# A change to a kernel

A Trainium2 kernel in raw Bass. Each change is traced through the code before it is run; then its result is given, and at the end why.

## The inputs

From the reference program:

~~~python
kernel_name = 'mk_gnn_ffn_d2_gnn_r16_41ebc5'
~~~

The reference program's inputs, by name, type and shape:

~~~text
x: float32 [6250, 256]
src: int32 [100000]
dst: int32 [100000]
edge_weight: float32 [100000]
L0_gnn_weight_l: float32 [256, 256]
L0_gnn_bias_l: float32 [256]
L0_gnn_weight_r: float32 [256, 256]
L0_gnn_bias_r: float32 [256]
L0_ffn_Wr: float32 [256, 8]
L0_ffn_br: float32 [8]
L0_ffn_W1: float32 [8, 256, 256]
L0_ffn_b1: float32 [8, 256]
L0_ffn_g1: float32 [8, 256]
L0_ffn_be1: float32 [8, 256]
L0_ffn_m1: float32 [8, 256]
L0_ffn_v1: float32 [8, 256]
L0_ffn_W2: float32 [8, 256, 256]
L0_ffn_b2: float32 [8, 256]
L0_ffn_g2: float32 [8, 256]
L0_ffn_be2: float32 [8, 256]
L0_ffn_m2: float32 [8, 256]
L0_ffn_v2: float32 [8, 256]
L0_ffn_Wo: float32 [8, 256, 256]
L0_ffn_bo: float32 [8, 256]
L1_gnn_weight: float32 [256, 256]
L1_gnn_bias: float32 [256]
L1_ffn_router_w: float32 [32, 256]
L1_ffn_router_b: float32 [32]
L1_ffn_W1: float32 [32, 256, 64]
L1_ffn_b1: float32 [32, 64]
L1_ffn_W2: float32 [32, 64, 256]
L1_ffn_b2: float32 [32, 256]
~~~

## The kernel

This version passes the check below. Parts that the changes do not touch are left out, as marked.

~~~python
from contextlib import ExitStack, contextmanager
import numpy as np
import concourse.bass as bass
from concourse import mybir
F32 = mybir.dt.float32
F32R = mybir.dt.float32r
BF16 = mybir.dt.bfloat16
I32 = mybir.dt.int32
U32 = mybir.dt.uint32
ALU = mybir.AluOpType
ACT = mybir.ActivationFunctionType
AX = mybir.AxisListType
P = 128
N_NODES = 6250
D = 256
F = D // P
# ... lines 17 to 21 left out
GT = 7
# ... lines 23 to 44 left out
def build(nc, x, src, dst, wgt, wl, wr, bl, br, gw, gbr, w1, b1, g1, be1, m1, v1,
          w2, b2, g2, be2, m2, v2, wo, bo, lw, lb, rw, rb, mw1, mb1, mw2, mb2, out):
    ctx = ExitStack()
    with ctx:
# ... lines 49 to 51 left out
        def sem(name):
            if lent[0]:
                return lent[0].pop(0)
            return ctx.enter_context(nc.semaphore(name))
        @contextmanager
        def borrowed(handles):
            lent[0] = list(handles)
            yield
            lent[0] = None
# ... lines 61 to 63 left out
        ident = sb("ident", [P, P])
# ... lines 65 to 73 left out
        bank = [ctx.enter_context(nc.psum_tensor(f"bank{i}", [P, 512], F32)) for i in range(8)]
        acc = sb("acc", [P, GT, D])
        part = sb("part", [P, GT, D])
        xn = sb("xn", [P, GT, D])
# ... lines 78 to 88 left out
        class LN:
            def __init__(s, n):
# ... lines 91 to 95 left out
                s.xn = sem(f"{n}_xn")
                s.tr = sem(f"{n}_tr")
                s.xt = sem(f"{n}_xt")
# ... lines 99 to 109 left out
        def ln_newton(dve, g, s):
# ... lines 111 to 121 left out
            dve.wait_ge(s.tr, g * GT)
        def ln_normalise(s, acc, xn, tiles):
            for k in tiles:
                nc.vector.tensor_scalar(xn[:, k, :], acc[:, k, :], mv[:, k, 0:1], rstd[:, k:k + 1],
                                        ALU.subtract, ALU.mult).then_inc(s.xn, 1)
        def ln_vector(dve, g, s, acc=acc, xn=xn):
# ... lines 128 to 130 left out
            ln_normalise(s, acc, xn, range(GT))
        def ln_root(act, g, s):
            act.wait_ge(s.var, g + 1)
            act.wait_ge(s.xn, g * GT)
            nc.scalar.activation(rstd[:, :], ve[:, :], ACT.Sqrt).then_inc(s.sd, 1)
        def ln_transpose(pe, g, s, xn=xn):
            for k in range(GT):
                pe.wait_ge(s.xn, g * GT + k + 1)
                pe.wait_ge(s.xt, g * GT + (k - 1 if k >= 2 else 0))
                for f in range(F):
                    last = nc.tensor.transpose(bank[k % 2][:, f * P:(f + 1) * P],
                                               xn[:, k, f * P:(f + 1) * P], ident[:, :])
                last.then_inc(s.tr, 1)
        def transposed(k):
            return bank[k % 2][:, 0:D].rearrange("p (f t) -> p f t", f=F)
        with ExitStack() as c1:
            def sb1(name, shape, dt=F32):
                return c1.enter_context(nc.sbuf_tensor(name, shape, dt))
            s_const = sem("s_const")
            s_zero = sem("s_zero")
            s_ezero = sem("s_ezero")
            s_eload = sem("s_eload")
            s_econv = sem("s_econv")
            s_etr = sem("s_etr")
            s_ecol = sem("s_ecol")
            s_w1 = sem("s_w1")
            s_bsum = sem("s_bsum")
            s_xin = [sem(f"s_xin{b}") for b in range(2)]
            s_mm = sem("s_mm")
            s_hcopy = sem("s_hcopy")
            s_hst = sem("s_hst")
            s_add1 = sem("s_add1")
            s_add2 = sem("s_add2")
            s_bst = sem("s_bst")
            s_idx = sem("s_idx")
            s_win = sem("s_win")
            s_winb = sem("s_winb")
            s_far = sem("s_far")
            s_farsum = sem("s_farsum")
            ln1 = LN("ln1")
            with ExitStack() as cc, nc.Block() as block:
                erow_i = sb1("erow_i", [TR, 3, GT, P], I32)
# ... lines 173 to 179 stand in the diff
                xb = (acc, part)
                idx_p = sb1("idx_p", [P, 1], I32)
                iota_i = sb1("iota_i", [P, SPAN], I32)
                rel_n = sb1("rel_n", [P, EDGE_TILES])
                node_i = sb1("node_i", [P, EDGE_TILES], I32)
                win_f = sb1("win_f", [1, EGROUPS])
                ones = sb1("ones", [P, P])
                far = sb1("far", [P, EDGE_TILES])
                far_n = sb1("far_n", [P, 3])
                outside = sb1("outside", [P, EDGE_TILES])
                far_all = sb1("far_all", [P, 1])
                @block.gpsimd
                def _(pool):
                    nc.gpsimd.memset(ident[:, :], 0.0).then_inc(s_idx, 1)
                    nc.gpsimd.memset(lower[:, :], 1.0).then_inc(s_idx, 1)
                    pool.wait_ge(s_idx, 2)
                    nc.gpsimd.affine_select(out=ident[:, :], in_=ident[:, :], compare_op=ALU.not_equal,
                                            fill=1.0, base=0, pattern=[[-1, P]],
                                            channel_multiplier=1).then_inc(s_const, 1)
                    nc.gpsimd.affine_select(out=lower[:, :], in_=lower[:, :], compare_op=ALU.is_gt,
                                            fill=0.0, base=0, pattern=[[-1, P]],
                                            channel_multiplier=1).then_inc(s_const, 1)
                    nc.gpsimd.iota(idx_p[:, :], pattern=[[0, 1]], base=ROWS,
                                   channel_multiplier=1).then_inc(s_const, 1)
                    nc.gpsimd.iota(iota_i[:, :], pattern=[[1, SPAN]], base=0,
                                   channel_multiplier=0).then_inc(s_const, 1)
                    first = node_i[:, :].rearrange("p (t j) -> p t j", t=NTILES)
                    nc.gpsimd.iota(first[:, :, 0:REACH], pattern=[[P, NTILES], [0, REACH]], base=-P,
                                   channel_multiplier=0).then_inc(s_const, 1)
                    nc.gpsimd.iota(first[:, :, REACH:], pattern=[[P, NTILES], [0, EDGE_TILES // NTILES - REACH]],
                                   base=0, channel_multiplier=0).then_inc(s_const, 1)
# ... lines 211 to 213 left out
                def _(sp):
                    for n, a in enumerate((src, dst, wgt)):
                        to = erow_i[:, n] if n < 2 else erow_i[:, n].bitcast(F32)
                        sp.dma_start(to, a.rearrange("(j r p) -> r j p", r=TR, p=P)).then_inc(s_eload, 16)
                    sp.dma_start(win_i[:, :], dst.rearrange("(g e) -> e g", e=U * P)[0:1, :],
                                 allow_slow_non_contiguous=True).then_inc(s_win, 16)
                    sp.dma_start(wlr[:, :, 0, :], wl.rearrange("(f p) d -> p f d", p=P)).then_inc(s_w1, 16)
                    sp.dma_start(wlr[:, :, 1, :], wr.rearrange("(f p) d -> p f d", p=P)).then_inc(s_w1, 16)
                    sp.dma_start(biases[:, 0, :], bl.partition_broadcast(P)).then_inc(s_w1, 16)
                    sp.dma_start(biases[:, 1, :], br.partition_broadcast(P)).then_inc(s_w1, 16)
                    sp.dma_start(xb[0][:, :, :], node_rows(x, 0)).then_inc(s_xin[0], 16)
                    def group(g, b, last=False):
                        if not last:
                            wait_apart(sp, s_add1, g * GT)
                            sp.dma_start(xb[1 - b][:, :, :], node_rows(x, g + 1)).then_inc(s_xin[1 - b], 16)
                        wait_apart(sp, s_hcopy, g * GT + GT)
                        sp.dma_start(node_rows(h_tab[0], g), hbuf[:, :, :]).then_inc(s_hst, 16)
                        wait_apart(sp, s_add2, g + 1)
                        sp.dma_start(node_rows(acc_tab[0][0], g), base[:, :, :]).then_inc(s_bst, 16)
                    with sp.Fori(0, GROUPS // 2) as i:
                        group(i * 2, 0)
                        group(i * 2 + 1, 1)
                    group(GROUPS - 1, 0, last=True)
                    sp.wait_ge(s_hst, 16 * GROUPS)
                    sp.wait_ge(s_bst, 16 * GROUPS)
                    sp.wait_ge(s_ezero, 16 * (5 * (TABLES[0] - 1) + 2))
                @block.scalar
                def _(act):
                    act.wait_ge(s_zero, 1)
                    act.dma_start(acc_tab[0][0][ROWS:TABLE_ROWS, :], zeros[:, 0:D]).then_inc(s_ezero, 16)
                    for u in range(1, TABLES[0]):
                        flat = acc_tab[0][u].rearrange("(p r) d -> p (r d)", p=P)
                        for c in range(5):
                            act.dma_start(flat[:, c * 2560:(c + 1) * 2560], zeros[:, :]).then_inc(s_ezero, 16)
                    act.dma_start(h_tab[0][ROWS:H_ROWS, :], zeros[0:SPAN, 0:D]).then_inc(s_ezero, 16)
                    for n, col in enumerate((src_f, dst_f, wgt_f)):
                        for j in range(GT):
                            act.wait_ge(s_etr, n * GT + j + 1)
                            nc.scalar.activation(col[:, j * TR:(j + 1) * TR],
                                                 bank[(n * GT + j) % 2][:, 0:TR], ACT.Copy).then_inc(s_ecol, 1)
                    def group(g, last=False):
# ... lines 255 to 261 stand in the diff
                        act.wait_ge(s_hst, g * 16)
                        for k in range(GT):
# ... lines 264 to 269 stand in the diff
                    group(GROUPS - 1, last=True)
                @block.tensor
                def _(pe):
                    pe.wait_ge(s_const, 1)
                    for n in range(3):
                        for j in range(GT):
                            i = n * GT + j
                            if n < 2:
                                pe.wait_ge(s_econv, n + 1)
                                rows = erow_f[:, n, j, :]
                            else:
                                pe.wait_ge(s_eload, 48)
                                rows = erow_i[:, 2, j, :].bitcast(F32)
                            if i >= 2:
                                pe.wait_ge(s_ecol, i - 1)
                            nc.tensor.transpose(bank[i % 2][:, 0:TR], rows,
                                                ident[0:TR, 0:TR]).then_inc(s_etr, 1)
                    pe.wait_ge(s_const, 7)
                    pe.wait_ge(s_winb, 2)
                    nc.tensor.matmul(bank[7][:, 0:EGROUPS], ones[0:1, :], win_f[:, :],
                                     start=True, stop=True).then_inc(s_winb, 1)
                    pe.wait_ge(s_far, 9)
# ... lines 292 to 310 stand in the diff
                    dve.wait_ge(s_const, 6)
                    nc.vector.tensor_copy(dump_row[:, :], idx_p[:, :])
                    nc.vector.tensor_copy(iota_w[:, :], iota_i[:, :])
                    nc.vector.tensor_copy(rel_n[:, :], node_i[:, :]).then_inc(s_bsum, 1)
                    dve.wait_ge(s_win, 16)
                    nc.vector.tensor_copy(win_f[:, :], win_i[:, :]).then_inc(s_winb, 2)
                    dve.wait_ge(s_eload, 48)
                    for n in range(2):
                        nc.vector.tensor_copy(erow_f[:, n], erow_i[:, n]).then_inc(s_econv, 1)
                    dve.wait_ge(s_winb, 3)
                    dve.wait_ge(s_ecol, 2 * GT)
                    nc.vector.tensor_tensor(rel_f[:, :].rearrange("p (g u) -> p g u", u=U),
                                            dst_f[:, :].rearrange("p (g u) -> p g u", u=U),
                                            bank[7][:, 0:EGROUPS].unsqueeze(2).broadcast_to([P, EGROUPS, U]),
                                            ALU.subtract).then_inc(s_far, 1)
                    dve.wait_ge(s_far, 1)
                    nc.vector.tensor_scalar(far[:, :], rel_f[:, :], float(SPAN), None, ALU.is_ge).then_inc(s_far, 1)
                    dve.wait_ge(s_far, 2)
                    nc.vector.scalar_tensor_tensor(far[:, :], rel_f[:, :], 0.0, far[:, :], ALU.is_lt, ALU.add,
                                                   accum_out=far_n[:, 0:1]).then_inc(s_far, 1)
                    dve.wait_ge(s_bsum, 1)
                    nc.vector.tensor_tensor(rel_n[:, :], dst_f[:, :], rel_n[:, :], ALU.subtract).then_inc(s_far, 1)
                    dve.wait_ge(s_far, 4)
                    nc.vector.tensor_scalar(outside[:, :], rel_n[:, :], float(2 * P), None, ALU.is_ge).then_inc(s_far, 1)
                    dve.wait_ge(s_far, 5)
                    nc.vector.scalar_tensor_tensor(outside[:, :], rel_n[:, :], 0.0, outside[:, :], ALU.is_lt, ALU.add,
                                                   accum_out=far_n[:, 1:2]).then_inc(s_far, 1)
                    dve.wait_ge(s_far, 6)
                    def between(a):
                        return a[:, :].rearrange("p (t j) -> p t j", t=NTILES)[:, :, REACH:-REACH]
                    nc.vector.tensor_scalar(between(outside), between(rel_n), float(P), None, ALU.is_ge).then_inc(s_far, 1)
                    dve.wait_ge(s_far, 7)
                    nc.vector.tensor_reduce(far_n[:, 2:3], between(outside), AX.XY, ALU.add).then_inc(s_far, 1)
                    dve.wait_ge(s_far, 8)
                    nc.vector.tensor_reduce(far_all[:, :], far_n[:, :], AX.X, ALU.add).then_inc(s_far, 1)
                    dve.wait_ge(s_far, 9)
                    dve.wait_ge(s_farsum, 1)
                    nc.vector.tensor_scalar(apart[:, :], bank[6][0:1, 0:1], 1.0, None, ALU.min).then_inc(s_far, 1)
                    dve.wait_ge(s_w1, 64)
# ... lines 350 to 355 stand in the diff
                        ln_variance(dve, g, ln1)
# ... lines 357 to 362 stand in the diff
                        dve.wait_ge(s_bst, g * 16)
                        for k in range(GT):
                            dve.wait_ge(s_mm, g * GT + k + 1)
                            nc.vector.tensor_tensor(base[:, k, :], bank[4 + k % 2][:, 0:D], xb[b][:, k, :],
                                                    ALU.add).then_inc(s_add1, 1)
                        dve.wait_ge(s_add1, g * GT + GT)
                        nc.vector.tensor_tensor(base[:, :, :], base[:, :, :],
                                                biases[:, 0, :].unsqueeze(1).broadcast_to([P, GT, D]),
                                                ALU.add).then_inc(s_add2, 1)
                    scales(0, 0, 0)
                    with dve.Fori(0, GROUPS // 2) as i:
                        group(i * 2, 0, i)
                        group(i * 2 + 1, 1, i + 1)
                    group(GROUPS - 1, 0, None, last=True)
        def edge_block(layer, gather_f, scatter_f, scatter_rows):
            n = f"e{layer}"
            s_row = [sem(f"{n}_row{b}") for b in range(2)]
            s_weights = sem(f"{n}_weights")
            s_count = sem(f"{n}_count")
            s_stage = sem(f"{n}_stage")
            s_gather = [[sem(f"{n}_gather{b}{u}") for u in range(U)] for b in range(2)]
            s_sum = sem(f"{n}_sum")
            s_copy = sem(f"{n}_copy")
            s_scatter = [sem(f"{n}_scatter{u}") for u in range(U)]
            s_zero = sem(f"{n}_zero")
            s_clear = sem(f"{n}_clear")
            with ExitStack() as c2, nc.Block() as block:
                def sb2(name, shape, dt=F32):
                    return c2.enter_context(nc.sbuf_tensor(f"{n}_{name}", shape, dt))
                zeros = sb2("zeros", [P, 2560])
                row = [sb2(f"row{b}", [P, U * P], I32) for b in range(2)]
                wmat = sb2("wmat", [P, 2, U, P])
                junk = sb2("junk", [P, U, P])
                count = sb2("count", [P, 2, U])
                t_idx = sb2("t_idx", [P, U])
                gidx = [sb2(f"gidx{b}", [P, U], I32) for b in range(2)]
                sidx = [sb2(f"sidx{b}", [P, U], I32) for b in range(2)]
                got = sb2("got", [P, 2, U, D])
# ... lines 401 to 517 left out
                def _(act):
                    with act.If(act.value_load(apart[:, :], min_val=0, max_val=1) == 1):
                        def body(i):
                            for b in range(2):
                                g = i * 2 + b
                                for u in range(U):
# ... lines 524 to 526 left out
                                    nc.scalar.activation(summed[:, b, u, :], bank[b * U + u][:, 0:D],
                                                         ACT.Copy).then_inc(s_copy, 1)
                        pairs_of(act, body)
        pair0 = [sem(f"pair0_{j}") for j in range(25)]
        with borrowed(pair0), ExitStack() as c2, nc.Block() as block:
# ... lines 532 to 665 left out
            def _(act):
                with act.If(act.value_load(apart[:, :], min_val=0, max_val=1) == 0):
                    def mix_copy(g, b):
                        act.wait_ge(s_mix, g + 1)
                        nc.scalar.activation(mix[b][:, :], bank[b][0:SPAN, :], ACT.Copy).then_inc(s_mixc, 1)
                    def sum_copy(g, b, early=False):
                        for u in range(U):
# ... lines 673 to 675 left out
                            nc.scalar.activation(summed[:, b, u, :], bank[2 + u][:, 0:D], ACT.Copy).then_inc(s_copy, 1)
# ... lines 677 to 689 left out
        with borrowed(pair0):
# ... lines 691 to 711 left out
        with ExitStack() as c3, nc.Block() as block:
# ... lines 713 to 730 left out
            s_xlo = sem("f_xlo")
            s_mm = [sem(f"f_mm{i}") for i in range(3)]
# ... lines 733 to 824 left out
            def _(act):
                act.wait_ge(s_bn, 1)
                nc.scalar.activation(scl[:, :, :, :], bnt[:, :, :, :], ACT.Sqrt).then_inc(s_bnroot, 1)
                for i in range(NPIECE):
                    act.wait_ge(s_wraw[i % 3], i // 3 * 16 + 16)
                    nc.scalar.activation(whi[i // EXPERTS0][:, i % EXPERTS0], raw[i % 3], ACT.Copy).then_inc(s_whi, 1)
                act.wait_ge(s_bn, 10)
                def operand(g):
                    act.wait_ge(s_xlo, g * GT)
                    for k in range(GT):
                        act.wait_ge(ln3.tr, g * GT + k + 1)
                        nc.scalar.activation(xraw[:, :, k * P:(k + 1) * P], transposed(k), ACT.Copy).then_inc(ln3.xt, 1)
                def upper_parts(g):
                    act.wait_ge(s_mm[0], g * (NS * F))
                    for k in range(GT):
                        act.wait_ge(ln3.xt, g * GT + k + 1)
                        nc.scalar.activation(xhi[:, :, k * P:(k + 1) * P], xraw[:, :, k * P:(k + 1) * P],
                                             ACT.Copy).then_inc(s_xhi, 1)
# ... lines 843 to 845 left out
                def gates(g):
                    for k in range(GT):
                        act.wait_ge(s_gtr, g * GT + k + 1)
                        act.wait_ge(s_gbo, g * GT)
                        nc.scalar.activation(gateT[:, k * P:(k + 1) * P], bank[k % 2][0:EXPERTS0, 0:P],
                                             ACT.Copy).then_inc(s_gt, 1)
                def group(g, last):
                    def relus(l, j):
                        si, e = STEPS[j]
                        n = SUBS[si][1] * P
                        for m in range(F):
                            act.wait_ge(s_mm[l], g * (NS * F) + j * F + m + 1)
# ... lines 858 to 863 left out
                        if l == 0:
                            if j >= 2:
                                act.wait_ge(s_mm[1], g * (NS * F) + (j - 1) * F)
                        else:
                            if j:
                                act.wait_ge(s_mm[2], g * OUTS + tiles_before(j))
                        nc.scalar.activation(hhi[l][j % (2 - l)][:, :, 0:n], rl[:, l, :, 0:n], ACT.Copy).then_inc(s_hi[l], 1)
# ... lines 871 to 885 left out
                    for k in range(GT):
                        act.wait_ge(ln4.tr, g * GT + k + 1)
                        nc.scalar.activation(x4[:, :, k * P:(k + 1) * P], transposed(k), ACT.Copy).then_inc(ln4.xt, 1)
# ... lines 889 to 892 left out
                    for k in range(GT):
                        act.wait_ge(s_hmm, g * GT + k + 1)
                        nc.scalar.activation(part[:, k, :], bank[2 + k % 2][:, 0:D], ACT.Copy).then_inc(s_hcopy, 1)
# ... lines 896 to 903 left out
            def _(pe):
                pe.wait_ge(s_small, 16 * 15)
                pe.wait_ge(s_wlo, NPIECE)
                def head(g, n):
                    ln_transpose(pe, g, ln3, xn)
                    pe.wait_ge(ln3.xt, g * GT + GT)
# ... lines 910 to 916 left out
                def gate_products(g):
                    for k in range(GT):
# ... lines 919 to 923 left out
                        nc.tensor.transpose(bank[k % 2][0:EXPERTS0, 0:P], gate[:, k, :], ident[:, :]).then_inc(s_gtr, 1)
# ... lines 925 to 930 left out
                def group(g, last_group):
                    pe.wait_ge(s_hcopy, g * GT)
                    pe.wait_ge(s_xhi, g * GT + GT)
                    pe.wait_ge(s_xlo, g * GT + GT)
                    def layer(l, j):
# ... lines 936 to 944 left out
                        for m in range(F):
# ... lines 946 to 951 left out
                            last.then_inc(s_mm[l], 1)
                    def output(j):
# ... lines 954 to 957 left out
                        for k in range(w):
# ... lines 959 to 967 left out
                            last.then_inc(s_mm[2], 1)
# ... lines 969 to 979 left out
                    ln_transpose(pe, g, ln4, xn4)
                    for k in range(GT):
                        pe.wait_ge(ln4.xt, g * GT + k + 1)
# ... lines 983 to 993 left out
            def _(dve):
# ... lines 995 to 997 left out
                steps = [
# ... lines 999 to 1004 left out
                    lambda: nc.vector.tensor_tensor(shf[:, :, :, :], bnp[:, :, 0], bnp[:, :, 3], ALU.subtract),
# ... lines 1006 to 1011 left out
                for i in range(NPIECE):
                    dve.wait_ge(s_whi, i + 1)
                    nc.vector.tensor_tensor(wlo[i // EXPERTS0][:, i % EXPERTS0], raw[i % 3],
                                            whi[i // EXPERTS0][:, i % EXPERTS0].bitcast(F32),
                                            ALU.subtract).then_inc(s_wlo, 1)
# ... lines 1017 to 1023 left out
                def logits(g):
                    dve.wait_ge(s_glog, g + 1)
                    base = g * 7
# ... lines 1027 to 1029 left out
                    dve.wait_ge(s_gate, base + 1)
                    nc.vector.tensor_reduce(gm[:, :], glog[:, :, :], AX.X, ALU.max).then_inc(s_gate, 1)
                    dve.wait_ge(s_gate, base + 2)
                    nc.vector.tensor_tensor(glog[:, :, :], glog[:, :, :],
                                            gm[:, :].unsqueeze(2).broadcast_to([P, GT, EXPERTS0]),
                                            ALU.subtract).then_inc(s_gate, 1)
                def lower_parts(g):
                    for k in range(GT):
                        dve.wait_ge(s_xhi, g * GT + k + 1)
                        nc.vector.tensor_tensor(xlo[:, :, k * P:(k + 1) * P], xraw[:, :, k * P:(k + 1) * P],
                                                xhi[:, :, k * P:(k + 1) * P].bitcast(F32), ALU.subtract).then_inc(s_xlo, 1)
                def gates(g):
                    base = g * 7
                    dve.wait_ge(s_gexp, g + 1)
                    nc.vector.tensor_reduce(gm[:, :], gate[:, :, :], AX.X, ALU.add).then_inc(s_gate, 1)
                    dve.wait_ge(s_gate, base + 4)
                    nc.vector.reciprocal(gm[:, :], gm[:, :]).then_inc(s_gate, 1)
                    dve.wait_ge(s_gate, base + 5)
# ... lines 1048 to 1050 left out
                    dve.wait_ge(s_gate, base + 6)
# ... lines 1052 to 1060 left out
                def group(g, last):
                    def lower_half(l, j):
                        n = SUBS[STEPS[j][0]][1] * P
                        dve.wait_ge(s_hi[l], g * NS + j + 1)
                        nc.vector.tensor_tensor(hlo[l][j % (2 - l)][:, :, 0:n], rl[:, l, :, 0:n],
                                                hhi[l][j % (2 - l)][:, :, 0:n].bitcast(F32),
                                                ALU.subtract).then_inc(s_lo[l], 1)
                    def add_out(j):
                        si, e = STEPS[j]
                        k0, w = SUBS[si]
                        for k in range(w):
                            i = tiles_before(j) + k
                            dve.wait_ge(s_mm[2], g * OUTS + i + 1)
# ... lines 1074 to 1078 left out
                    for j in range(NS + 2):
# ... lines 1080 to 1089 left out
                        if not last:
                            if j == AHEAD:
                                dve.wait_ge(ln4.xn, g * GT)
                                dve.wait_ge(tb3.used, (g + 1) * (N - 1) + N - 1)
                                ln_stats(g + 1, ln3, pre)
                            if j == AHEAD + 1:
                                ln_variance(dve, g + 1, ln3)
                            if j == AHEAD + 3:
                                ln_newton(dve, g + 1, ln3)
                                ln_normalise(ln3, pre, xn, range(0, 2))
                            if j == AHEAD + 4:
                                ln_normalise(ln3, pre, xn, range(2, 5))
                            if j == AHEAD + 5:
                                ln_normalise(ln3, pre, xn, range(5, GT))
                    if not last:
                        dve.wait_ge(ln3.xn, (g + 2) * GT)
                    dve.wait_ge(s_out, g * OUTS + OUTS)
                    dve.wait_ge(s_lo[1], g * NS + NS)
                    ln_vector(dve, g, ln4, acc, xn4)
                    dve.wait_ge(ln4.xn, g * GT + GT)
                    nc.vector.tensor_tensor(acc[:, :, :], acc[:, :, :],
                                            lbs[:, :].unsqueeze(1).broadcast_to([P, GT, D]), ALU.add).then_inc(s_base, 1)
                    if not last:
                        logits(g + 1)
                        lower_parts(g + 1)
                        gates(g + 1)
                dve.wait_ge(tb3.used, N - 1)
                ln_vector(dve, 0, ln3, pre, xn)
                logits(0)
                lower_parts(0)
                gates(0)
# ... lines 1121 to 1127 stand in the diff
            s_got = [sem(f"n1_got{r}") for r in range(RING)]
            s_gidx = sem("n1_gidx")
            s_msg = sem("n1_msg")
            s_hi = sem("n1_hi")
            s_lo = sem("n1_lo")
            s_hot = sem("n1_hot")
            s_prod = sem("n1_prod")
            s_accin = sem("n1_accin")
            s_sum = sem("n1_sum")
            s_stats = sem("n1_stats")
            s_aggr = sem("n1_aggr")
            s_var = sem("n1_var")
            s_sd = sem("n1_sd")
            s_newton = sem("n1_newton")
            s_xn = sem("n1_xn")
            s_tr = sem("n1_tr")
            s_xt = sem("n1_xt")
            s_xsplit = sem("n1_xsplit")
            s_log = sem("n1_log")
            s_pick = sem("n1_pick")
            s_oh = sem("n1_oh")
            s_ohtr = sem("n1_ohtr")
            s_oht = sem("n1_oht")
            s_wt = sem("n1_wt")
            s_wup = sem("n1_wup")
            s_wsplit = sem("n1_wsplit")
            s_sel = sem("n1_sel")
            s_selc = sem("n1_selc")
            s_h = sem("n1_h")
            s_r = sem("n1_r")
            s_used = sem("n1_used")
            s_y = sem("n1_y")
# ... lines 1160 to 1178 left out
            xnt = sb4("n1_xnt", [P, 2, F, P])
# ... lines 1180 to 1199 left out
            PIECES = ((0, GT * P, acc), (GT * P, GT * P, part), (2 * GT * P, EXPERTS1 * HID1 - 2 * GT * P, xn))
# ... lines 1201 to 1229 left out
            def _(pool):
                with pool.If(pool.value_load(apart[:, :], min_val=0, max_val=1) == 0):
                    nc.gpsimd.iota(iota_i[:, :], pattern=[[1, 2 * P]], base=0, channel_multiplier=0).then_inc(s_node, 1)
                    first = node_i[:, :].rearrange("p (t j) -> p t j", t=NTILES)
                    nc.gpsimd.iota(first[:, :, 0:REACH], pattern=[[P, NTILES], [0, REACH]], base=-P,
                                   channel_multiplier=0).then_inc(s_node, 1)
                    nc.gpsimd.iota(first[:, :, REACH:], pattern=[[P, NTILES], [0, EDGE_TILES // NTILES - REACH]],
                                   base=0, channel_multiplier=0).then_inc(s_node, 1)
                    pool.wait_ge(s_gidx, 1)
                    for s in range(EGROUPS):
                        if s == RING:
                            nc.gpsimd.iota(io_i[:, :], pattern=[[1, EXPERTS1]], base=0, channel_multiplier=0).then_inc(s_sel, 1)
# ... lines 1242 to 1244 left out
                            nc.gpsimd.affine_select(out=v, in_=v, compare_op=ALU.not_equal, fill=0.0, base=0,
# ... lines 1246 to 1281 left out
            def _(act):
                with act.If(act.value_load(apart[:, :], min_val=0, max_val=1) == 0):
                    def messages(s):
                        act.wait_ge(s_got[s % RING], (s // RING + 1) * (16 * U))
                        for u in range(U):
                            c = s * U + u
                            last = nc.scalar.activation(got[:, s % RING, u, :], got[:, s % RING, u, :], ACT.Copy,
# ... lines 1289 to 1293 left out
                        nc.scalar.activation(mhi[:, s % 2, :, :], got[:, s % RING, :, :], ACT.Copy).then_inc(s_hi, 1)
                    messages(0)
                    for s in range(SLOTS):
# ... lines 1297 to 1312 left out
                        if t is not None:
# ... lines 1314 to 1319 left out
                            nc.scalar.activation(xnt[:, t % 2, :, :], turned, ACT.Copy).then_inc(s_xt, 1)
                            if t >= 2 * GS:
                                act.wait_ge(s_h, (t // GS - 1) * PAIRS)
                            nc.scalar.activation(xnh[:, b, :, at:at + P], turned, ACT.Copy).then_inc(s_xt, 1)
                        t = tile_at(s, AT_MASK)
                        if t is not None:
# ... lines 1326 to 1329 left out
                            nc.scalar.activation(ohT[:, b, at:at + P], bank[3][0:EXPERTS1, P:2 * P], ACT.Copy)
                            nc.scalar.activation(ohTb[:, b, at:at + P], bank[3][0:EXPERTS1, P:2 * P],
                                                 ACT.Copy).then_inc(s_oht, 1)
                        if s in WEIGHT_SLOTS:
# ... lines 1334 to 1336 left out
                            nc.scalar.activation(w1h[:, :, at:at + n], raw(i), ACT.Copy).then_inc(s_wup, 1)
            @block.tensor
            def _(pe):
                with pe.If(pe.value_load(apart[:, :], min_val=0, max_val=1) == 0):
# ... lines 1341 to 1354 left out
                    def hidden(n):
# ... lines 1356 to 1362 left out
                        to = bank[n % 2][:, 0:w]
                        for f in range(F):
                            hi_w, lo_w = w1h[:, f, q * P:(q + 1) * P], w1l[:, f, q * P:(q + 1) * P]
                            hi_x, lo_x = xnh[:, g % 2, f, 0:w], xnl[:, g % 2, f, 0:w]
                            nc.tensor.matmul(to, hi_w, hi_x, start=(f == 0), stop=False)
                            nc.tensor.matmul(to, hi_w, lo_x, start=False, stop=False)
                            nc.tensor.matmul(to, lo_w, hi_x, start=False, stop=False)
                        nc.tensor.matmul(to, sel[:, q * P:(q + 1) * P], ohTb[:, g % 2, 0:w],
# ... lines 1371 to 1383 left out
                    for s in range(SLOTS):
# ... lines 1385 to 1387 left out
                        if t is not None:
                            pe.wait_ge(s_xn, t + 1)
                            pe.wait_ge(s_xt, 2 * t)
                            for f in range(F):
                                last = nc.tensor.transpose(bank[2][:, f * P:(f + 1) * P],
                                                           xnr[:, t % 2, f * P:(f + 1) * P], ident[:, :])
                            last.then_inc(s_tr, 1)
                        t = tile_at(s, AT_LOG)
                        if t is not None:
# ... lines 1397 to 1399 left out
                            for f in range(F):
                                last = nc.tensor.matmul(bank[3][:, 0:EXPERTS1], xnt[:, t % 2, f, :], rws[:, f, :],
# ... lines 1402 to 1404 left out
                        if t is not None:
                            pe.wait_ge(s_oh, t + 1)
                            nc.tensor.transpose(bank[3][0:EXPERTS1, P:2 * P], oh[:, t % 2, :], ident[:, :]).then_inc(s_ohtr, 1)
                        n = step_at(s)
                        if n is not None:
                            if n == 0:
                                pe.wait_ge(s_selc, 2)
                                pe.wait_ge(s_wsplit, 3)
# ... lines 1413 to 1417 left out
            def _(dve):
                with dve.If(dve.value_load(apart[:, :], min_val=0, max_val=1) == 0):
# ... lines 1420 to 1422 left out
                    nc.vector.tensor_tensor(rel_n[:, :], dst_f[:, :], node_i[:, :], ALU.subtract).then_inc(s_node, 1)
                    dve.wait_ge(s_node, 5)
                    def messages(s):
# ... lines 1426 to 1432 left out
                        nc.vector.tensor_tensor(mlo[:, s % 2, :, :], got[:, s % RING, :, :],
                                                mhi[:, s % 2, :, :].bitcast(F32), ALU.subtract).then_inc(s_lo, 1)
                    messages(0)
                    for s in range(SLOTS):
# ... lines 1437 to 1457 left out
                        if t is not None:
# ... lines 1459 to 1472 left out
                            nc.vector.tensor_scalar(xnr[:, t % 2, :], row(t), mean[:, t, 0:1], r,
                                                    ALU.subtract, ALU.mult).then_inc(s_xn, 1)
                        t = tile_at(s, AT_LOG)
                        if t is not None:
                            b, at = group_slot(t)
                            dve.wait_ge(s_xt, 2 * t + 2)
                            if t >= 2 * GS:
                                dve.wait_ge(s_h, (t // GS - 1) * PAIRS)
                            nc.vector.tensor_tensor(xnl[:, b, :, at:at + P], xnt[:, t % 2, :, :],
                                                    xnh[:, b, :, at:at + P].bitcast(F32), ALU.subtract).then_inc(s_xsplit, 1)
                        t = tile_at(s, AT_PICK)
                        if t is not None:
                            if t == 0:
                                dve.wait_ge(s_sel, 3)
                                nc.vector.tensor_copy(sel[:, :], sel_f[:, :]).then_inc(s_selc, 1)
                                nc.vector.tensor_copy(io_f[:, :], io_i[:, :]).then_inc(s_selc, 1)
                                dve.wait_ge(s_selc, 2)
                            dve.wait_ge(s_wt, 128)
                            dve.wait_ge(s_log, t + 1)
                            nc.vector.tensor_tensor(lg[:, :], bank[3][:, 0:EXPERTS1], rbs[:, :], ALU.add).then_inc(s_pick, 1)
                            wait_apart(dve, s_pick, t * 4 + 1)
                            nc.vector.max(mx[:, :], lg[:, :]).then_inc(s_pick, 1)
                            wait_apart(dve, s_pick, t * 4 + 2)
                            nc.vector.max_index(mi[:, :], mx[:, :], lg[:, :]).then_inc(s_pick, 1)
                            dve.wait_ge(s_pick, t * 4 + 3)
                            nc.vector.tensor_copy(mf[:, :], mi[:, 0:1]).then_inc(s_pick, 1)
                            dve.wait_ge(s_pick, t * 4 + 4)
                            if t >= 2:
                                dve.wait_ge(s_ohtr, t - 1)
                            nc.vector.tensor_scalar(oh[:, t % 2, :], io_f[:, :], mf[:, 0:1], None,
                                                    ALU.is_equal).then_inc(s_oh, 1)
                        if s in WEIGHT_SLOTS:
                            i = WEIGHT_SLOTS.index(s)
                            at, n, _ = PIECES[i]
# ... lines 1507 to 1513 stand in the diff
            def sb5(name, shape, dt=F32):
                return c5.enter_context(nc.sbuf_tensor(name, shape, dt))
            ln5 = LN("ln5")
            tb5 = Tables("m")
            s_wt = sem("m_wt")
            s_sel = sem("m_sel")
            s_selc = sem("m_selc")
            s_log = sem("m_log")
            s_lg = sem("m_lg")
            s_mx = sem("m_mx")
            s_mi = sem("m_mi")
            s_mf = sem("m_mf")
            s_oh = sem("m_oh")
            s_ohtr = sem("m_ohtr")
            s_oht = sem("m_oht")
            s_h = sem("m_h")
            s_m = sem("m_m")
            s_r = sem("m_r")
            s_hm = sem("m_hm")
            s_used = sem("m_used")
            s_y = sem("m_y")
            s_st = sem("m_st")
            w1s = sb5("w1s", [P, F, EXPERTS1 * HID1])
            w2s = sb5("w2s", [P, PAIRS, D])
            b1s = sb5("b1s", [P, PAIRS])
            b2s = sb5("b2s", [EXPERTS1, D])
            b2u = sb5("b2u", [EXPERTS1, D])
            rws = sb5("rws", [P, F, EXPERTS1])
            rbs = sb5("rbs", [P, EXPERTS1])
            io_i = sb5("io_i", [P, EXPERTS1], I32)
            io_f = sb5("io_f", [P, EXPERTS1])
            sel_f = sb5("sel_f", [EXPERTS1, PAIRS * P])
            sel = sb5("sel", [EXPERTS1, PAIRS * P], BF16)
            xnt = sb5("xnt5", [P, F, GT * P])
# ... lines 1548 to 1560 left out
            def _(pool):
                with pool.If(pool.value_load(apart[:, :], min_val=0, max_val=1) == 1):
                    nc.gpsimd.iota(io_i[:, :], pattern=[[1, EXPERTS1]], base=0, channel_multiplier=0).then_inc(s_sel, 1)
# ... lines 1564 to 1566 left out
                    nc.gpsimd.affine_select(out=v, in_=v, compare_op=ALU.not_equal, fill=1.0, base=0,
# ... lines 1568 to 1585 left out
            def _(act):
                with act.If(act.value_load(apart[:, :], min_val=0, max_val=1) == 1):
                    act.wait_ge(s_wt, 96)
                    with act.Fori(0, GROUPS) as g:
                        ln_root(act, g, ln5)
                        act.wait_ge(s_h, g * NS5)
                        for k in range(GT):
                            act.wait_ge(ln5.tr, g * GT + k + 1)
                            nc.scalar.activation(xnt[:, :, k * P:(k + 1) * P], transposed(k), ACT.Copy).then_inc(ln5.xt, 1)
                        act.wait_ge(s_used, g * NS5)
                        for k in range(GT):
                            act.wait_ge(s_ohtr, g * GT + k + 1)
                            nc.scalar.activation(ohT[:, k * P:(k + 1) * P], bank[k % 2][0:EXPERTS1, 0:P],
                                                 ACT.Copy)
                            nc.scalar.activation(ohTb[:, k * P:(k + 1) * P], bank[k % 2][0:EXPERTS1, 0:P],
                                                 ACT.Copy).then_inc(s_oht, 1)
# ... lines 1602 to 1609 left out
            def _(pe):
                with pe.If(pe.value_load(apart[:, :], min_val=0, max_val=1) == 1):
                    pe.wait_ge(s_wt, 96)
                    pe.wait_ge(s_selc, 2)
                    with pe.Fori(0, GROUPS) as g:
                        pe.wait_ge(s_r, g * NS5)
                        ln_transpose(pe, g, ln5)
                        pe.wait_ge(s_hm, g * NS5)
                        for k in range(GT):
                            pe.wait_ge(ln5.xt, g * GT + k + 1)
                            for f in range(F):
                                last = nc.tensor.matmul(bank[2][:, k * EXPERTS1:(k + 1) * EXPERTS1],
                                                        xnt[:, f, k * P:(k + 1) * P], rws[:, f, :],
                                                        start=(f == 0), stop=(f == F - 1))
                        last.then_inc(s_log, 1)
                        for k in range(GT):
# ... lines 1626 to 1628 left out
                            nc.tensor.transpose(bank[k % 2][0:EXPERTS1, 0:P], oh[:, k, :], ident[:, :]).then_inc(s_ohtr, 1)
                        pe.wait_ge(s_oht, g * GT + GT)
                        def hidden(j):
# ... lines 1632 to 1636 left out
                            for f in range(F):
                                last = nc.tensor.matmul(bank[j % 2][:, 0:n], w1s[:, f, q * P:(q + 1) * P],
                                                        xnt[:, f, k0 * P:k0 * P + n], start=(f == 0), stop=(f == F - 1))
# ... lines 1640 to 1708 left out
        both.__exit__(None, None, None)
# ... lines 1710 to 1748 left out
~~~

## The check

Each version is built for the chip and then run in the instruction-level simulator with its race detector on. The run must end, and the outputs must be finite and agree with the reference within bounds. A version can fail by a data race, a semaphore race, a deadlock, NaN or inf, wrong values, a read of memory that it has not written, or a refusal by the build. The simulator fills memory that was never written with NaN and refuses most reads of bytes that still belong to an earlier tile. The race detector takes semaphore waits and drains, with what follows from them, as order. Queue order serves between TensorE's matmuls and transposes, except in the row-tile case below; on another engine it does not order a compute instruction's write after an earlier compute instruction's read, whatever the distance. It also counts as data races, when nothing orders them, two engines on one PSUM bank and 32-partition quadrant, reads included; two matmuls from different row tiles of one tiling mode into one bank and quadrant; and two Pool instructions in which different Q7 cores both read or both write the same 16 partitions, the cores being counted from each operand's start partition. A wait on an engine's compute instruction covers its earlier compute instructions. Most reads of SBUF or PSUM bytes last written under another tensor's name are refused, padding included.

## Change 1, to the kernel above

~~~diff
--- before.py
+++ after.py
@@ -173,7 +173,13 @@
                 erow_f = sb1("erow_f", [TR, 2, GT, P])
                 wlr = sb1("wlr", [P, F, 2, D])
                 biases = sb1("biases", [P, 2, D])
-                xnt = sb1("xnt", [P, F, GT * P])
+                wlr_hi = sb1("wlr_hi", [P, F, 2 * D], F32R)
+                wlr_lo = sb1("wlr_lo", [P, F, 2 * D], F32R)
+                s_wup = sem("s_wup")
+                s_wsplit = sem("s_wsplit")
+                xn_hi = sb1("xn_hi", [P, F, GT * P], F32R)
+                xn_lo = sb1("xn_lo", [P, F, GT * P], F32R)
+                s_xlo = sem("s_xlo")
                 hbuf = sb1("hbuf", [P, GT, D])
                 base = sb1("base", [P, GT, D])
                 zeros = sb1("zeros", [P, 2560])
@@ -255,7 +261,7 @@
                         for k in range(GT):
                             act.wait_ge(ln1.tr, g * GT + k + 1)
                             act.wait_ge(s_mm, g * GT)
-                            nc.scalar.activation(xnt[:, :, k * P:(k + 1) * P], transposed(k),
+                            nc.scalar.activation(xn_hi[:, :, k * P:(k + 1) * P], transposed(k),
                                                  ACT.Copy).then_inc(ln1.xt, 1)
                         if not last:
                             ln_root(act, g + 1, ln1)
@@ -264,6 +270,9 @@
                             act.wait_ge(s_mm, g * GT + k + 1)
                             nc.scalar.activation(hbuf[:, k, :], bank[2 + k % 2][:, 0:D],
                                                  ACT.Copy).then_inc(s_hcopy, 1)
+                    act.wait_ge(s_w1, 64)
+                    nc.scalar.activation(wlr_hi[:, :, :], wlr[:, :, :, :].rearrange("p f w d -> p f (w d)"),
+                                         ACT.Copy).then_inc(s_wup, 1)
                     ln_root(act, 0, ln1)
                     with act.Fori(0, GROUPS - 1) as g:
                         group(g)
@@ -292,19 +301,30 @@
                     nc.tensor.matmul(bank[6][0:1, 0:1], far_all[:, :], ones[:, 0:1],
                                      start=True, stop=True).then_inc(s_farsum, 1)
                     pe.wait_ge(s_ecol, 3 * GT)
-                    pe.wait_ge(s_w1, 64)
+                    pe.wait_ge(s_wsplit, 1)
                     with pe.Fori(0, GROUPS) as g:
-                        ln_transpose(pe, g, ln1)
+                        for k in range(GT):
+                            pe.wait_ge(ln1.xn, g * GT + k + 1)
+                            pe.wait_ge(ln1.xt, g * GT + (k - 1 if k >= 2 else 0))
+                            pe.wait_ge(s_xlo, g * GT + (k - 1 if k >= 2 else 0))
+                            for f in range(F):
+                                last = nc.tensor.transpose(bank[k % 2][:, f * P:(f + 1) * P],
+                                                           xn[:, k, f * P:(f + 1) * P], ident[:, :])
+                            last.then_inc(ln1.tr, 1)
                         for k in range(GT):
                             pe.wait_ge(ln1.xt, g * GT + k + 1)
+                            pe.wait_ge(s_xlo, g * GT + k + 1)
                             done = g * GT + (k - 1 if k >= 2 else 0)
                             pe.wait_ge(s_hcopy, done)
                             pe.wait_ge(s_add1, done)
                             for w in range(2):
+                                to = bank[2 + 2 * w + k % 2][:, 0:D]
                                 for f in range(F):
-                                    last = nc.tensor.matmul(bank[2 + 2 * w + k % 2][:, 0:D],
-                                                            xnt[:, f, k * P:(k + 1) * P], wlr[:, f, w, :],
-                                                            start=(f == 0), stop=(f == F - 1))
+                                    hi_x, lo_x = xn_hi[:, f, k * P:(k + 1) * P], xn_lo[:, f, k * P:(k + 1) * P]
+                                    hi_w, lo_w = wlr_hi[:, f, w * D:(w + 1) * D], wlr_lo[:, f, w * D:(w + 1) * D]
+                                    nc.tensor.matmul(to, hi_x, hi_w, start=(f == 0), stop=False)
+                                    nc.tensor.matmul(to, hi_x, lo_w, start=False, stop=False)
+                                    last = nc.tensor.matmul(to, lo_x, hi_w, start=False, stop=(f == F - 1))
                             last.then_inc(s_mm, 1)
                 @block.vector
                 def _(dve):
@@ -350,6 +370,9 @@
                     nc.vector.tensor_tensor(biases[:, 0, :], biases[:, 0, :], biases[:, 1, :],
                                             ALU.add).then_inc(s_bsum, 1)
                     dve.wait_ge(s_bsum, 2)
+                    dve.wait_ge(s_wup, 1)
+                    nc.vector.tensor_tensor(wlr_lo[:, :, :], wlr[:, :, :, :].rearrange("p f w d -> p f (w d)"),
+                                            wlr_hi[:, :, :].bitcast(F32), ALU.subtract).then_inc(s_wsplit, 1)
                     def scales(g, b, visit):
                         dve.wait_ge(s_xin[b], visit * 16 + 16)
                         ln_stats(g, ln1, xb[b])
@@ -357,6 +380,12 @@
                         ln_newton(dve, g, ln1)
                     def group(g, b, next_visit, last=False):
                         ln_normalise(ln1, xb[b], xn, range(GT))
+                        dve.wait_ge(s_mm, g * GT)
+                        for k in range(GT):
+                            dve.wait_ge(ln1.xt, g * GT + k + 1)
+                            nc.vector.tensor_tensor(xn_lo[:, :, k * P:(k + 1) * P], transposed(k),
+                                                    xn_hi[:, :, k * P:(k + 1) * P].bitcast(F32),
+                                                    ALU.subtract).then_inc(s_xlo, 1)
                         if not last:
                             dve.wait_ge(ln1.xn, g * GT + GT)
                             scales(g + 1, 1 - b, next_visit)
@@ -1121,7 +1150,7 @@
                 with dve.Fori(0, GROUPS - 1) as g:
                     group(g, False)
                 group(GROUPS - 1, True)
-        pair1 = [sem(f"pair1_{j}") for j in range(48)]
+        pair1 = [sem(f"pair1_{j}") for j in range(45)]
         with borrowed(pair1), ExitStack() as c4, nc.Block() as block:
             def sb4(name, shape, dt=F32):
                 return c4.enter_context(nc.sbuf_tensor(name, shape, dt))
@@ -1507,7 +1536,7 @@
                             dve.wait_ge(s_wup, i + 1)
                             nc.vector.tensor_tensor(w1l[:, :, at:at + n], raw(i), w1h[:, :, at:at + n].bitcast(F32),
                                                     ALU.subtract).then_inc(s_wsplit, 1)
-        both = borrowed(pair1)
+        both = borrowed(pair1 + pair0[21:])
         both.__enter__()
         edge_block(1, src_f, dst_f, dst)
         with ExitStack() as c5, nc.Block() as block:
~~~

### Trace

1. The diff, hunk by hunk.
- Hunk 1: `xnt` goes; `wlr_hi`, `wlr_lo` [128, 2, 512], `xn_hi`, `xn_lo` [128, 2, 896] come in, all F32R; new semaphores `s_wup`, `s_wsplit`, `s_xlo`.
- Hunk 2: the ScalarE copy of `transposed(k)` (bank 0/1) writes `xn_hi`, still raising `ln1.xt`.
- Hunk 3: ScalarE waits `s_w1` 64, copies `wlr` into `wlr_hi`, raises `s_wup`.
- Hunk 4: TensorE waits `s_wsplit`; the transpose loop is inlined with a wait on `s_xlo`; three matmuls per `f` into banks 2 to 5.
- Hunk 5: VectorE forms `wlr_lo`, raises `s_wsplit`.
- Hunk 6: VectorE reads bank `k % 2` and `xn_hi`, writes `xn_lo`, raises `s_xlo`.
- Hunks 7 and 8: `pair1` shrinks from 48 to 45; the last borrow gets `pair1 + pair0[21:]`.

2. Weights. ScalarE reads `wlr` after `act.wait_ge(s_w1, 64)`, the full count of four DMAs. VectorE reads `wlr` after its own `s_w1` wait and `wlr_hi` after `dve.wait_ge(s_wup, 1)`. TensorE lost `s_w1` but waits `s_wsplit` 1, which follows `s_wup` and `s_w1`. Can this chain block? The ScalarE copy comes after the 21 `s_ecol` copies, which need `s_etr` from TensorE, which needs `s_econv` from VectorE, all earlier than the `s_wup` wait. The copy itself needs only DMAs. The chain runs through.

3. Operands. `p f w d -> p f (w d)` on `wlr` [128, 2, 2, 256] gives [128, 2, 512], matching; column `w * D` starts weight `w`. The VectorE subtract takes one PSUM input, `transposed(k)` [128, 2, 128], and one SBUF input of that shape; the Trainium skill, page "PSUM — Partial Sum Buffer", allows one PSUM tensor input per VectorE instruction. Outputs are 256 fp32 columns, inside one bank; `start` is set on the first of six matmuls, `stop` on the last. F32R outputs from ScalarE and VectorE: the declarations of `xhi`, `xlo` are left out, though `.bitcast(F32)` on `xhi` points to the same form. The Trainium skill does not say more on it.

4. Banks 0/1, two readers. ScalarE reads bank `k % 2`, then VectorE reads it after `dve.wait_ge(ln1.xt, g * GT + k + 1)`. Can ScalarE's next read of that bank meet VectorE's read? Group 0: ScalarE's read of tile 2 waits `ln1.tr` 3; transpose 2 waits `s_xlo` 1, so VectorE's read of tile 0 is over. Tile 6: transpose waits `xt` 5 and `s_xlo` 5, tile 4's readers, same bank 0. Group 1, tile 0: waits `xt` 7 and `s_xlo` 7, covering tile 6 of group 0 (bank 0) and, through VectorE's earlier instructions, tile 5 (bank 1). Last group `G-1`, tile 1: `s_xlo` 7(G-1), same reasoning. While VectorE reads bank 0, ScalarE reads bank 1 or TensorE writes bank 1: different banks. No conflict arises.

5. `xn_hi`. Written by ScalarE after `act.wait_ge(s_mm, g * GT)`, so last group's matmuls are done. The new reader is VectorE: its read for tile k of group g-1 precedes `s_xlo` 7(g-1)+k+1, which the matmul of that tile waits on, and `s_mm` 7g follows. The overwrite is ordered transitively.

6. `xn_lo`. Written after `dve.wait_ge(s_mm, g * GT)` (0, 7, 14, ...), which covers the earlier matmul reads and, through `pe.wait_ge(s_xlo, ...)`, the earlier writes. Read after `pe.wait_ge(s_xlo, g * GT + k + 1)`: 1 for g=0,k=0; 14 for g=1,k=6. Every byte of both tiles is written under its own name before the first matmul of that tile.

7. Deadlock in the loop? Group 0: VectorE issues seven normalises (`xn` reaches 7), passes `s_mm` 0, waits `xt` 1. TensorE transposes tiles 0 and 1; ScalarE copies; VectorE raises `s_xlo` 1; transpose 2 goes, and so on to 7. ScalarE then sits in `ln_root(act, 1)` for `var` 2, which VectorE gives in `scales(1, ...)` after its seven subtracts; those need only `xt`, already given. Matmul 2 waits `s_hcopy` 1 and `s_add1` 1, produced after the root and the Newton step. `ln_newton` ends its printed part on `s.tr` at 7, met since all seven transposes are done. Group 1: `dve.wait_ge(s_mm, 7)` was met in group 0's add loop. Each group adds 7 to `s_xlo`, from one engine, like `xt`. No cycle forms.

8. Instruction shape. The inlined loop now has three waits in a row on register values before a transpose, and the matmul loop four. The kernel has a helper `wait_apart` whose body is left out; whether consecutive waits hit a builder limit cannot be read here. The matmul loop had three plain register waits before the change.

9. Semaphore total. Three added, three removed from `pair1`: these two changes balance. The three new `sem` calls run with `lent[0]` unset, so they allocate.

10. Does the `c4` block fit in 45? Printed names from `s_gidx` to `s_y` number 31; add `RING` for `s_got`, plus `s_node` and others in left-out lines. `RING` is left out. If the list empties, `if lent[0]:` is false and `sem` allocates fresh handles, which would raise the total; the limit is then the question and the total cannot be formed.

11. The last borrow has 45 + 4 = 49 handles against 48 before. `edge_block` takes 2+3+2U+2+U+2 = 9+3U; `c5` takes 18 printed, plus `LN` and `Tables`. With banks `b * U + u` over two `b`, U is at most 4: 21 for the edge block, leaving at most 27 for `c5`. The same 9+3U = 21 is what `edge_block` takes from `pair0` in the second borrow, so `pair0[21:]` is untouched there if U is 4.

12. Are `pair0[21:]` at zero? The last borrow reaches up to three of them, indices 21 to 23, on the `apart == 1` path. The first `pair0` block has ScalarE under `apart == 0`, so its handles are raised on the other path, provided all its engines are so guarded; those lines are left out. With `apart == 0` the `c5` engines printed are skipped; with `apart == 1` the first `pair0` block's are. On either path each handle has one user, as far as printed.

13. Space. Growth per partition is 4096×2 + 7168×2 − 7168 = 15360 bytes; the block's total cannot be formed. Accuracy: the dropped `lo_x`·`lo_w` term is second order in the split error.

14. No fault follows from the printed lines. The riskiest new access is VectorE's read of banks 0/1 beside ScalarE's read and TensorE's next transpose, closed by `dve.wait_ge(ln1.xt, g * GT + k + 1)` and `pe.wait_ge(s_xlo, g * GT + (k - 1 if k >= 2 else 0))`. The open risks are a refusal over semaphore count, space or F32R handling, then handle reuse. The version is expected to pass.

Verdict before the run: it passes the check (chance of passing: 77 in 100).

### Result

The version passed the check. It also gave the right result on a Trainium2 chip.

## Why change 1 passed

A near version failed with a data race:

~~~text
PsumBankConflict: PSUM bank conflict (core 0): DVE READ(bank2) and the earlier Activation READ(bank2) both use PSUM bank 2, partitions 0-31, and nothing orders them: the earlier instruction is Activation instruction #49 and engine DVE is only synchronized with Activation instructions through #48.
Prior Instruction I-264 : ACT Activation wait:S[s_mm]>=R[Activation_tmp_216] out=[dt.float32@hbuf_set:[[1792, 128], [1, 256]]] in=[dt.float32@bank2_set:[[512, 128], [1, 256]], 0, 1, 0] func=ActivationFunctionType.Copy  update:S[s_hcopy]++1
[cut]
~~~

From that version to this one:

~~~diff
--- before.py
+++ after.py
@@ -269,5 +269,5 @@
                         for k in range(GT):
                             act.wait_ge(s_mm, g * GT + k + 1)
-                            nc.scalar.activation(hbuf[:, k, :], bank[2 + k % 4][:, 0:D],
+                            nc.scalar.activation(hbuf[:, k, :], bank[2 + k % 2][:, 0:D],
                                                  ACT.Copy).then_inc(s_hcopy, 1)
                     act.wait_ge(s_w1, 64)
@@ -315,13 +315,15 @@
                             pe.wait_ge(ln1.xt, g * GT + k + 1)
                             pe.wait_ge(s_xlo, g * GT + k + 1)
-                            done = g * GT + (k - 3 if k >= 4 else 0)
+                            done = g * GT + (k - 1 if k >= 2 else 0)
                             pe.wait_ge(s_hcopy, done)
                             pe.wait_ge(s_add1, done)
-                            to = bank[2 + k % 4][:, :]
-                            for f in range(F):
-                                hi_x, lo_x = xn_hi[:, f, k * P:(k + 1) * P], xn_lo[:, f, k * P:(k + 1) * P]
-                                nc.tensor.matmul(to, hi_x, wlr_hi[:, f, :], start=(f == 0), stop=False)
-                                nc.tensor.matmul(to, hi_x, wlr_lo[:, f, :], start=False, stop=False)
-                                last = nc.tensor.matmul(to, lo_x, wlr_hi[:, f, :], start=False, stop=(f == F - 1))
+                            for w in range(2):
+                                to = bank[2 + 2 * w + k % 2][:, 0:D]
+                                for f in range(F):
+                                    hi_x, lo_x = xn_hi[:, f, k * P:(k + 1) * P], xn_lo[:, f, k * P:(k + 1) * P]
+                                    hi_w, lo_w = wlr_hi[:, f, w * D:(w + 1) * D], wlr_lo[:, f, w * D:(w + 1) * D]
+                                    nc.tensor.matmul(to, hi_x, hi_w, start=(f == 0), stop=False)
+                                    nc.tensor.matmul(to, hi_x, lo_w, start=False, stop=False)
+                                    last = nc.tensor.matmul(to, lo_x, hi_w, start=False, stop=(f == F - 1))
                             last.then_inc(s_mm, 1)
                 @block.vector
@@ -391,5 +393,5 @@
                         for k in range(GT):
                             dve.wait_ge(s_mm, g * GT + k + 1)
-                            nc.vector.tensor_tensor(base[:, k, :], bank[2 + k % 4][:, D:2 * D], xb[b][:, k, :],
+                            nc.vector.tensor_tensor(base[:, k, :], bank[4 + k % 2][:, 0:D], xb[b][:, k, :],
                                                     ALU.add).then_inc(s_add1, 1)
                         dve.wait_ge(s_add1, g * GT + GT)
~~~

The change most easily breaks on PSUM banks read by both ScalarE and VectorE. The deciding rule comes from the check and from the Trainium skill, page "PSUM — Partial Sum Buffer": two engines may not use one bank and quadrant unordered, reads included, even at disjoint columns. The message agrees with the page.

The near version put both products in one bank. ScalarE read `bank[2 + k % 4][:, 0:D]` and VectorE read `bank[2 + k % 4][:, D:2 * D]`, each behind `s_mm` at `g * GT + k + 1`, with no wait on the other: hence "DVE READ(bank2) and the earlier Activation READ(bank2)". I-264 is the `hbuf` copy; the VectorE read is likely the `base` add.

This version keeps `bank[2 + 2 * w + k % 2][:, 0:D]`: `w = 0` lands in banks 2 and 3 for ScalarE, `w = 1` in banks 4 and 5 for `bank[4 + k % 2]` on VectorE. TensorE rewrites them after `s_hcopy` and `s_add1` reach `done`.

Banks 0 and 1 do gain a second reader. `dve.wait_ge(ln1.xt, g * GT + k + 1)` puts it after ScalarE's copy, and the `s_xlo` wait before each transpose holds the next write. A version without those waits is not run.

The trace in hindsight. Step 11 miscounts: by its own count the edge block takes at most 21 of the 49 handles, so at least 28 are left for `c5`, not "at most 27", and step 12's "up to three" rests on the same figure. Step 4 decided it, ordering the two readers of banks 0 and 1; steps 5 to 7 closed `xn_hi`, `xn_lo` and the loop. The trace did not state that banks 2/3 and 4/5 have separate readers, where the near version failed.

Steps 8 and 10 to 13 rested on left-out lines; step 11's bound on U borrowed `b * U + u`, and step 3 inferred F32R use from `.bitcast(F32)`. The result settles the build doubts: semaphore count, space, F32R operands, consecutive waits. It settles accuracy and handle reuse for the `apart` path these inputs take; the other path is likely not run.

To carry over. When a change rearranges matmul outputs in PSUM or adds a reader to a bank, list the engines reading each bank and check that every ScalarE/VectorE pair is either on different banks or quadrants or ordered, for instance by a semaphore; disjoint columns of one bank and quadrant do not separate them.
